# A change to a kernel

A Trainium2 kernel in raw Bass. Each change is traced through the code before it is run; then its result is given, and at the end why.

## The inputs

From the reference program:

~~~python
kernel_name = 'mk_xattn_ffn_d2_seqx_r8_c8e7ea'
~~~

The reference program's inputs, by name, type and shape:

~~~text
x: float32 [8, 128, 256]
ctx_2048: float32 [8, 128, 256]
L0_xattn_ssm_kernel: float32 [16, 256]
L0_xattn_D: float32 [16]
L0_ffn_Wr: float32 [256, 8]
L0_ffn_Wg: float32 [8, 256, 256]
L0_ffn_Wu: float32 [8, 256, 256]
L0_ffn_Wd: float32 [8, 256, 256]
L1_xattn_theta_w: float32 [64, 128]
L1_xattn_theta_b: float32 [64]
L1_xattn_phi_w: float32 [64, 128]
L1_xattn_phi_b: float32 [64]
L1_xattn_g_w: float32 [64, 128]
L1_xattn_g_b: float32 [64]
L1_xattn_ln_gamma: float32 [64, 256]
L1_xattn_ln_beta: float32 [64, 256]
L1_xattn_out_w: float32 [128, 64]
L1_xattn_out_b: float32 [128]
L1_ffn_gate_w: float32 [32, 256]
L1_ffn_w11: float32 [32, 128, 256]
L1_ffn_w33: float32 [32, 128, 256]
L1_ffn_w22: float32 [32, 256, 128]
L1_ffn_sw1: float32 [256, 256]
L1_ffn_sw2: float32 [256, 256]
L1_ffn_sw3: float32 [256, 256]
~~~

## The kernel

This version passes the check below. Parts that the changes do not touch are left out, as marked.

~~~python
from contextlib import ExitStack
import concourse.bass as bass
from concourse import mybir
P = 128
B, S, D = 8, 128, 256
TOK = B * S
KB = D // P
HALF = TOK // 2
HEADS, HD = 16, 8
PAIRS = HD * HD
KPAD = P - 1 + D + 1
UP_W = 2 * D
LAT = 64
E0, UNITS0 = 8, 16
E1, UNITS1 = 32, 34
GROUPS, GSIZE, TOPG, TOPK1 = 8, 4, 4, 6
ROUTE_SCALE = 2.5
SWIGLU_LIMIT = 7.0
EPS = 1e-5
TILES, TILE = (3, 2), (104, 112)
CHUNK = tuple(c * t for c, t in zip(TILES, TILE))
TOPK = (2, TOPK1)
EXPERTS = (E0, E1)
UPE = (2, 1)
MAXC = tuple(-(-(TOK * k // c + e) * u // 4) * 4 // u for k, e, u, c in zip(TOPK, EXPERTS, UPE, CHUNK))
ROW0 = (0, MAXC[0] * CHUNK[0])
PER_TURN = tuple(4 // u for u in UPE)
ADDED = tuple(e - t for e, t in zip(EXPERTS, PER_TURN))
PRE = ((0, 0), (11, 23))
PRES = PRE[1][1] - PRE[1][0]
FIXED_CHUNKS = tuple(a - t for a, t in zip(ADDED, PER_TURN))
BUFS = 3
EARLY, INIT1 = 24, 12
TOEPS = 4
ROW = D + 4
NOWHERE = 1 << 24
LOWEST = -3.0e38
TAKEN = 9.0
PAD = -5.0
def build(nc, x_d, ctx_d, ctxr_d, filt_d, skip_d, wr_d, up0_d, down0_d, theta_d, theta_b_d, phi_d, phi_b_d, g_d, g_b_d,
          gamma_d, beta_d, outw_d, outb_d, gate_d, up1_d, down1_d, out_d, filt_s, rows_s, y0_s, y1_s):
    f32, f32r, i32 = mybir.dt.float32, mybir.dt.float32r, mybir.dt.int32
    ACT = mybir.ActivationFunctionType
    ALU = mybir.AluOpType
    AX = mybir.AxisListType
    def view(t, offset, dims):
        base = t[:]
        return bass.AP(base.tensor, base.offset + offset, [list(base.ap[0])] + [list(d) for d in dims])
    with ExitStack() as stack:
# ... lines 50 to 65 left out
        hT_hi = sb("hT_hi", [P, KB, TOK], f32r)
        hT_lo = sb("hT_lo", [P, KB, TOK], f32r)
# ... lines 68 to 70 left out
        up_raw = [sb(f"up_raw{i}", [P, UP_W]) for i in range(4)]
        down_raw = [sb(f"down_raw{i}", [P, D]) for i in range(4)]
        w_hi = [sb(f"w_hi{i}", [P, UP_W], f32r) for i in range(2)]
        w_lo = [sb(f"w_lo{i}", [P, UP_W], f32r) for i in range(2)]
# ... lines 75 to 94 left out
        before = sb("before", [P, P])
# ... lines 96 to 99 left out
        slot_i = sb("slot_i", [P, TOPK1, B], i32)
# ... lines 101 to 110 left out
        ids = sb("ids", [P, TOPK1 - BUFS, B], i32)
        experts_i = [sb(f"experts_i{i}", [1, MAXC[1]], i32) for i in range(2)]
        more_f = sb("more_f", [1, 1])
        more_i = [sb(f"more_i{i}", [1, 1], i32) for i in range(2)]
# ... lines 115 to 145 left out
        def pre_home(e):
            own, e = PRES - 4, e - PRE[1][0]
# ... lines 148 to 152 left out
        def scoped(name, shape, dt=f32):
            return scope.enter_context(nc.sbuf_tensor(name, shape, dt))
        ctxr_sb = scoped("ctxr_sb", [P, KB, B, P])
        toep = [scoped(f"toep{i}", [P, D]) for i in range(TOEPS)]
        kv = [scoped(f"kv{i}", [P, KB, B * PAIRS]) for i in range(2)]
        qT = scoped("qT", [P, HEADS, KB, B * HD])
        prod = [scoped(f"prod{i}", [P, KB * B, HD, HD]) for i in range(2)]
        scope.close()
        phT = scoped("phT", [LAT, B, D])
        gx = scoped("gx", [P, B, KB, LAT])
        prob = [scoped(f"prob{i}", [P, KB, D]) for i in range(2)]
        probT = [scoped(f"probT{i}", [P, KB, D]) for i in range(2)]
        tx = scoped("tx", [LAT, B, D])
        scope.close()
        up_copy = [scoped(f"up_copy{i}", [P, HALF]) for i in range(2)]
        silu_g = [scoped(f"silu_g{i}", [P, HALF]) for i in range(2)]
# ... lines 169 to 175 stand in the diff
        banks = stack.enter_context(nc.psum_tensor("banks", [P, 8 * 512], f32))
        bank = [banks[:, i * 512:(i + 1) * 512] for i in range(8)]
        filt_in, ctx_in, par_in, rw_in = (sem(n) for n in (
            "filt_in", "ctx_in", "par_in", "rw_in"))
        x_in = [sem(f"x_in{i}") for i in range(2)]
        ctxr_in = sem("ctxr_in")
        filt_summed, filt_out = sem("filt_summed"), sem("filt_out")
        toep_in = [sem(f"toep_in{i}") for i in range(TOEPS)]
        pool_made, dve_consts = sem("pool_made"), sem("dve_consts")
        IDENT_MADE, EMPTY_MADE, HALF_MADE, ONES_MADE, POOL_CONSTS = 2, 4, 5, 6, 7
        dve_step = sem("dve_step")
# ... lines 187 to 201 left out
        y_in_done = [[sem(f"y_in_done{k}_{i}") for i in range(4 if k else 2)] for k in range(3)]
# ... lines 203 to 206 left out
        class Ffn:
            def __init__(self, n):
                self.up_in = [sem(f"up_in{n}_{i}") for i in range(4)]
                self.down_in = [sem(f"down_in{n}_{i}") for i in range(4)]
                self.rows_in = [sem(f"rows_in{n}_{i}") for i in range(4 // UPE[n])]
                self.sent = [sem(f"sent{n}_{i}") for i in range(4 // UPE[n])]
                (self.w_hi_made, self.w_split, self.xT_turned, self.x_hi_made, self.x_split, self.up_done,
                 self.silu_made, self.hid_made, self.down_done, self.y_made, self.ticked) = (
                    sem(f"{name}{n}") for name in (
                        "w_hi_made", "w_split", "xT_turned", "x_hi_made", "x_split", "up_done", "silu_made",
                        "hid_made", "down_done", "y_made", "ticked"))
# ... lines 218 to 231 left out
        up_d, down_d, y_s = [up0_d, up1_d], [down0_d, down1_d], [y0_s, y1_s]
        MAXT = [MAXC[n] * UPE[n] // 4 for n in range(2)]
        MINT = [EXPERTS[n] * UPE[n] // 4 for n in range(2)]
        FIXED = [MINT[n] - 2 for n in range(2)]
        def step_slot(i, r, ahead):
            return (r + ahead) % 4, i + (r + ahead) // 4
        def chunk_of(n, i, r, ahead):
            t = r + ahead
            if UPE[n] == 1:
                return 4 * i + t, True, True, t % 4, i + t // 4
            return 2 * i + t // 2, t % 2 == 0, t % 2 == 1, (t // 2) % 2, i + t // 4
        def run_steps(eng, n, step):
            for i in range(FIXED[n]):
                for r in range(4):
                    step(i, r, i == 0, False)
            turns, more = load_turns(eng, n)
            with eng.Fori(FIXED[n], more + (MINT[n] - 1)) as i:
                for r in range(4):
                    step(i, r, False, False)
# ... lines 251 to 256 stand in the diff
            eng.wait_ge(table_made, n + 1)
            more = eng.value_load(more_i[n][0:1, 0:1], min_val=0, max_val=MAXT[n] - MINT[n])
            return more + MINT[n], more
        BY_DVE, LATE_ACT = (4, 5), (6, 7)
        def wait_normed(eng, k, batches):
            eng.wait_ge(normed[1], 6 * k + min(batches, 4) + max(batches - 6, 0))
            if batches > 4:
# ... lines 264 to 271 stand in the diff
            return bank[2 + par][:, 0:KB * CHUNK[1]].rearrange("p (k c) -> p k c", k=KB)
        def y_home(n, par, t):
            first = 6 * 512 if n == 0 else (4 + par) * 512
            return banks[0:TILE[n], first + t * D:first + (t + 1) * D]
        def is_pre(n, c):
            return isinstance(c, int) and PRE[n][0] <= c < PRE[n][1]
        def weights_in(f, n, kind, c, slot, filled):
            if is_pre(n, c):
                return pre_in, 32 * PRES
            skipped = 0 if isinstance(c, int) and c < PRE[n][0] else (PRE[n][1] - PRE[n][0]) // 4
            return (f.up_in, f.down_in)[kind][slot], 16 * (filled - skipped) + 16
        def up_home(n, c, slot):
            return pre_home(c)[:, 0:UP_W] if is_pre(n, c) else up_raw[slot][:]
        def down_home(n, c, slot):
            return pre_home(c)[:, UP_W:UP_W + D] if is_pre(n, c) else down_raw[slot][:]
# ... lines 287 to 296 left out
        def _(sp):
# ... lines 298 to 305 left out
            def load_toeplitz(h):
                src = bass.AP(filt_s.tensor, filt_s.offset + h * KPAD, [[1, P], [1, D]])
# ... lines 308 to 311 left out
            chunk_rows = [rows_s[ROW0[n]:ROW0[n] + MAXC[n] * CHUNK[n]] for n in range(2)]
            rows_v = [chunk_rows[n].rearrange("(c p) w -> p c w", p=TILE[n]) for n in range(2)]
            def empty_rows(n, chunk, count):
                sp.dma_start(rows_v[n][:, chunk * TILES[n]:(chunk + count) * TILES[n]],
                             empty[0:TILE[n]].unsqueeze(1).to_broadcast([TILE[n], count * TILES[n], ROW]))\
# ... lines 317 to 327 left out
            for n in range(2):
                f, upe = ffns[n], UPE[n]
                if n == 1:
# ... lines 331 to 335 left out
                    for e in range(*PRE[1]):
                        if e == PRE[1][1] - 4:
                            sp.wait_ge(ctx_added, 1)
                            sp.wait_ge(th_done, 4)
                        if e == PRE[1][1] - 2:
                            sp.wait_ge(sc_done, B)
                        sp.dma_start(pre_home(e)[:, 0:UP_W], up1_d[e]).then_inc(pre_in, 16)
                        sp.dma_start(pre_home(e)[:, UP_W:UP_W + D], down1_d[e]).then_inc(pre_in, 16)
# ... lines 344 to 348 left out
                rows = chunk_rows[n].rearrange("(c t p) w -> c p t w", t=TILES[n], p=TILE[n])
                def units(i, r, last):
                    ahead = 2 // upe
                    if isinstance(i, int):
                        c = chunk_of(n, i, r, 0)[0]
                        return c, c + ahead, c + ahead
                    if last:
                        t = r // upe
                        return ADDED[n] + t, ADDED[n] + t + ahead, MAXC[n] - PER_TURN[n] + t + ahead
                    c = chunk_of(n, i, r, 0)[0]
                    code = sp.value_load(experts_i[n][0:1, bass.ds(c - FIXED_CHUNKS[n], 1)], min_val=0,
                                         max_val=MAXC[n] * EXPERTS[n] ** 2 - 1)
                    return code % EXPERTS[n], (code // EXPERTS[n]) % EXPERTS[n], code // EXPERTS[n] ** 2
                def of_unit(w, e, part):
                    if isinstance(e, int):
                        return w[n][e * upe + part]
                    return w[n][bass.ds(e * upe + part, 1)].squeeze(0)
                def rows_of(c):
                    return rows[c] if isinstance(c, int) else rows[bass.ds(c, 1)].squeeze(0)
                def load(dst, src, done):
                    sp.dma_start(dst, src).then_inc(done, 16)
                for r in range(2):
                    if r < 2 // upe:
                        wait_sent(r)
                        load(rowbuf[r][0:TILE[n], 0:TILES[n]], rows_of(r), f.rows_in[r])
                    if not is_pre(n, r):
                        load(up_raw[r][:], of_unit(up_d, r // upe, r % upe), f.up_in[r])
                held = [None]
                def step(i, r, first, last):
                    s = 4 * i + r
                    if r % upe == 0:
                        held[0] = units(i, r, last)
                    here, later, region = held[0]
                    own, own_later = (upe == 1 and is_pre(n, s + t) for t in (0, 2))
                    down_src = None if own else of_unit(down_d, here, r % upe)
                    if first and not own:
# ... lines 385 to 387 left out
                    if not (last and r >= 2):
                        c, first_unit, _, cslot, _ = chunk_of(n, i, r, 2)
                        slot, _ = step_slot(i, r, 2)
                        up_src, rows_src = None if own_later else of_unit(up_d, later, r % upe), rows_of(region)
                        if not first:
                            sp.wait_ge(f.w_split, s - 1)
                        elif r >= 2:
                            sp.wait_ge(f.w_split, r - 1)
                            if upe == 1:
                                sp.wait_ge(f.x_split, r - 1)
                            else:
                                sp.wait_ge(f.x_split, 1)
                        if first and first_unit:
                            wait_sent(c)
                        if first_unit:
                            load(rowbuf[cslot][0:TILE[n], 0:TILES[n]], rows_src, f.rows_in[cslot])
                        if not own_later:
                            load(up_raw[slot][:], up_src, f.up_in[slot])
                    if not first and not own:
                        sp.wait_ge(f.down_done, s - 3)
                        load(down_raw[r][:], down_src, f.down_in[r])
                def load_y(k):
# ... lines 410 to 413 left out
                    for i in range(parts):
                        sp.dma_start(y_in[k][:, w * i:w * i + w],
                                     y_s[n][k * TOK + w * i * P:k * TOK + (w * i + w) * P]
                                     .rearrange("(b p) d -> p b d", p=P)).then_inc(y_in_done[k % 3][i], 16)
                per_turn = 4 // upe
                early = TOPK[n] - per_turn
                turns = run_steps(sp, n, step)
                if early:
                    for slot in range(per_turn):
                        sp.wait_ge(f.sent[slot], 16 * TILES[n] * (turns - 1))
                    for k in range(early):
                        load_y(k)
                for slot in range(per_turn):
                    sp.wait_ge(f.sent[slot], 16 * TILES[n] * turns)
                    load_y(early + slot)
# ... lines 429 to 434 left out
        def _(pool):
# ... lines 436 to 441 left out
            nc.gpsimd.memset(empty[:, D + 1:D + 2].bitcast(i32), NOWHERE).then_inc(pool_made, 1)
            nc.gpsimd.memset(minus_half[:], -0.5).then_inc(pool_made, 1)
            def power(k):
                for g in range(2):
                    bs = slice(4 * g, 4 * g + 4)
# ... lines 447 to 471 left out
            for n in range(2):
                c, first, last, add = CHUNK[n], ADDED[n], MAXC[n] - PER_TURN[n], EXPERTS[n] - PER_TURN[n]
                for table, step, base, base_last in ((main_row[n], c, 0, last * c),
                                                     (jump_row[n], -c, (first - 1) * c, (first - 1 - last) * c)):
# ... lines 476 to 480 left out
            nc.gpsimd.iota(staged[:, :, :, D + 1].bitcast(i32), pattern=[[P, B], [TOK, BUFS]], base=0,
# ... lines 482 to 486 left out
            for n in range(2):
                f = ffns[n]
                if n == 1:
                    for u in range(2):
                        pool.wait_ge(s_w_hi, u + 1)
                        nc.gpsimd.tensor_tensor(w_lo[u][:], up_raw[u][:], w_hi[u][:].bitcast(f32), ALU.subtract)\
# ... lines 493 to 508 left out
                    .then_inc(nth_made, 1)
                pool.wait_ge(rows_init, 16 * (HEADS // 2 - 1 + (EARLY, MAXC[1])[n] // INIT1))
                for k in range(TOPK[n]):
                    pool.wait_ge(slots_made, n * TOPK[0] + k + 1)
                    for b in range(B):
                        if k == 0:
                            pool.wait_ge(h_staged, n * B + b + 1)
                        nc.gpsimd.indirect_dma_start(
                            out=rows_s, out_offset=bass.IndirectOffsetOnAxis(ap=slot_i[:, k, b:b + 1], axis=0),
                            in_=staged[:, b, k % BUFS, :], in_offset=None).then_inc(rows_sent[k], 16)
                def send(i, r, ahead):
# ... lines 520 to 526 stand in the diff
                    if not isinstance(c, int) or c == fixed:
                        nc.gpsimd.tensor_tensor(tick[:], ident[0:1, 0:1], ident[0:1, 0:1], ALU.mult)\
# ... lines 529 to 542 stand in the diff
                    pool.wait_ge(ctx_in, 16)
                    nc.gpsimd.tensor_tensor(x_sb[:], x_sb[:], ctx_sb[:], ALU.add).then_inc(ctx_added, 1)
                    def power2(g):
                        pool.wait_ge(var2_ready, g + 1)
                        bs = slice(4 * g, 4 * g + 4)
                        nc.gpsimd.tensor_tensor(rstd2[:, bs], veps2[:, bs], minus_half[0:LAT].to_broadcast([LAT, 4]),
                                                ALU.pow).then_inc(rstd2_ready, 1)
                    def gamma(c):
                        pool.wait_ge(z_made, 2 * c + 2)
                        chunk = tx[:, 2 * c:2 * c + 2]
                        nc.gpsimd.tensor_tensor(chunk, chunk, gamma_sb[:].unsqueeze(1).to_broadcast([LAT, 2, D]),
# ... lines 554 to 566 left out
        def _(act):
# ... lines 568 to 575 left out
            def normalise_group(k, g):
                act.wait_ge(shift_ready, 2 * k + g + 1)
                for b in (LATE_ACT if g else range(4)):
                    nc.scalar.activation(h_sb[:, b], x_sb[:, b], ACT.Identity, bias=shift[:, b:b + 1],
                                         scale=rstd[:, b:b + 1]).then_inc(normed[1], 1)
            def load_table(func, place):
                nc.scalar.activation(idle[:, place:place + 1], ident[0:1, 0:1], func)
# ... lines 583 to 585 left out
            for n, w in enumerate((wr_sb, gate_sb)):
                nc.scalar.activation(rw[n][:, :, 0:EXPERTS[n]], w[:], ACT.Copy).then_inc(rw_hi_made, 1)
            act.wait_ge(pool_made, IDENT_MADE)
            for c in range(4):
                act.wait_ge(att_turned, c + 1)
                for blk in range(KB):
                    src = bank[c][:].rearrange("p (b k h i) -> p k b h i", b=2, k=KB, i=HD)[:, blk]
                    dst = qT[:, :, blk].rearrange("p h (b i) -> p b h i", i=HD)[:, 2 * c:2 * c + 2]
                    last = nc.scalar.activation(dst, src, ACT.Copy)
                last.then_inc(q_copied, 1)
            for n in range(2):
                f, ne = ffns[n], EXPERTS[n]
                load_table((ACT.Exp, ACT.Sigmoid)[n], 2 * n)
                if n == 1:
                    act.wait_ge(s_up_in, 64)
                    for u in range(2):
                        nc.scalar.activation(w_hi[u][:], up_raw[u][:], ACT.Copy).then_inc(s_w_hi, 1)
                for c in range(4):
# ... lines 604 to 607 left out
                    nc.scalar.activation(hT_hi[:, k, half * HALF:(half + 1) * HALF], bank[c][:], ACT.Copy)\
                        .then_inc(hT_hi_made, 1)
                for c in range(2):
                    act.wait_ge(lgT_done, 2 * n + c + 1)
                    nc.scalar.activation(up_copy[c][0:2 * ne, :], bank[4 + c][0:2 * ne, :], ACT.Copy)\
# ... lines 613 to 619 left out
                def shared_silu(q):
# ... lines 621 to 623 left out
                    nc.scalar.activation(silu_g[q % 2][:], bank[4][:], ACT.Silu).then_inc(s_silu, 1)
                    act.wait_ge(s_u_done, q + 1)
                    nc.scalar.activation(up_copy[q % 2][:], bank[5][:], ACT.Copy).then_inc(s_u_copied, 1)
                for b in range(B):
# ... lines 628 to 630 left out
                    nc.scalar.activation(staged[:, b, 0:copies, 0:D],
                                         h_sb[:, b].unsqueeze(1).to_broadcast([P, copies, D]), ACT.Copy)\
                        .then_inc(h_staged, 1)
                if n == 0:
                    load_table(ACT.Silu, 1)
                if n == 1:
                    shared_silu(2)
                    shared_silu(3)
                    for c in range(4):
                        act.wait_ge(s_down, 4)
                        half, k = c % 2, c // 2
                        nc.scalar.activation(yT[:, k, half * HALF:(half + 1) * HALF], bank[c][:], ACT.Copy)\
                            .then_inc(yT_copied, 1)
                def high_parts(i, r, ahead):
                    c, first_unit, _, cslot, _ = chunk_of(n, i, r, ahead)
# ... lines 646 to 657 stand in the diff
                        return
                    act.wait_ge(f.down_done, 4 * i + r + ahead + 1)
# ... lines 660 to 680 stand in the diff
                for c in range(4):
                    act.wait_ge(th_done, c + 1)
                    nc.scalar.activation(thT[0:LAT, 2 * c:2 * c + 2].rearrange("p b t -> p (b t)"), bank[c][0:LAT, :],
                                         ACT.Identity, bias=theta_b[:]).then_inc(th_copied, 1)
                normalise_group(2, 0)
                normalise_group(2, 1)
                for c in range(4):
                    act.wait_ge(ph_done, c + 1)
                    nc.scalar.activation(phT[:, 2 * c:2 * c + 2].rearrange("p b t -> p (b t)"), bank[4 + c][0:LAT, :],
                                         ACT.Identity, bias=phi_b[:]).then_inc(ph_copied, 1)
                def exps(b):
# ... lines 692 to 699 left out
                def copy_pT(b):
# ... lines 701 to 703 left out
                    nc.scalar.activation(probT[b % 2][:].rearrange("p k t -> p (k t)"), bank[6 + b % 2][:], ACT.Copy)\
                        .then_inc(pT_copied, 1)
                def copy_tx(b):
                    act.wait_ge(tx_done, b + 1)
                    nc.scalar.activation(tx[:, b], bank[2 + b % 2][0:LAT, 0:D], ACT.Copy).then_inc(tx_copied, 1)
                def spread_out(g):
                    act.wait_ge(shift_made, g + 1)
                    for b in range(4 * g, 4 * g + 4):
                        nc.scalar.activation(tx[:, b], tx[:, b], ACT.Identity, scale=rstd2[:, b:b + 1],
# ... lines 713 to 731 left out
        def _(dve):
# ... lines 733 to 745 left out
            def variances(k, g):
# ... lines 747 to 749 left out
                bs = slice(4 * g, 4 * g + 4)
                nc.vector.tensor_scalar(veps[:, bs], mv[:, bs, 1], EPS, None, ALU.add).then_inc(var_ready, 1)
            def shifts1(k, g):
                bs = slice(4 * g, 4 * g + 4)
# ... lines 754 to 756 left out
            def norm_step(k, q):
# ... lines 758 to 761 left out
                elif q == 3:
                    variances(k, 1)
                    shifts1(k, 1)
                    for b in BY_DVE:
                        nc.vector.tensor_scalar(h_sb[:, b, :], x_sb[:, b, :], mv[:, b, 0:1], rstd[:, b:b + 1],
                                                ALU.subtract, ALU.mult).then_inc(normed[0], 1)
            def split_rows(n, c):
                dve.wait_ge(hT_hi_made, 4 * n + c + 1)
                half, k = c // 2, c % 2
                cols = slice(half * HALF, (half + 1) * HALF)
                nc.vector.tensor_tensor(hT_lo[:, k, cols], bank[c][:], hT_hi[:, k, cols].bitcast(f32),
                                        ALU.subtract).then_inc(hT_lo_made, 1)
            def add_banks(turned, wait, first_bank, added=0):
                for c in range(4):
                    dve.wait_ge(turned, wait + c)
# ... lines 777 to 795 left out
            for n, w in enumerate((wr_sb, gate_sb)):
                dve.wait_ge(rw_hi_made, n + 1)
                e = EXPERTS[n]
                nc.vector.tensor_tensor(rw[n][:, :, e:2 * e], w[:], rw[n][:, :, 0:e].bitcast(f32), ALU.subtract)\
# ... lines 800 to 824 left out
            for n in range(2):
                f, upe = ffns[n], UPE[n]
# ... lines 827 to 829 left out
                if n == 0:
# ... lines 831 to 837 left out
                    nc.vector.tensor_tensor(ex[:], logit[:, :, 0:E0], top8[:, :, 0:1].to_broadcast([P, B, E0]),
                                            ALU.subtract).then_inc(act_gate_in, 1)
# ... lines 840 to 854 left out
                else:
# ... lines 856 to 875 left out
                    for bh in range(2):
                        bs = slice(4 * bh, 4 * bh + 4)
# ... lines 878 to 906 left out
                link(nc.vector.tensor_scalar(ch, have, float(CHUNK[n]), None, ALU.is_gt))
                for more in range(2, -(-TOK // CHUNK[n])):
                    link(nc.vector.scalar_tensor_tensor(out=ch, in0=have, scalar=float(more * CHUNK[n]), in1=ch,
# ... lines 910 to 913 left out
                link(nc.vector.scalar_tensor_tensor(out=jump[:, 0:ne], in0=before_e, scalar=float(CHUNK[n]),
                                                    in1=jump_row[n][:], op0=ALU.mult, op1=ALU.add))
                link(nc.vector.scalar_tensor_tensor(out=sf, in0=within, scalar=float(CHUNK[n]),
# ... lines 917 to 921 left out
                def chunk_table():
                    ahead, per_turn, added = 2 // UPE[n], PER_TURN[n], float(ADDED[n])
                    count = MAXC[n] - FIXED_CHUNKS[n]
                    no = chunk_no[:, FIXED_CHUNKS[n]:MAXC[n] + ahead]
                    expert, extra, tail = (t[:, 0:count + ahead] for t in (expert_f, extra_f, is_last))
                    ends, over = ends_f[:, 0:ne], past[:, 0:count + ahead, 0:ne]
                    link(nc.vector.tensor_scalar(ends, ce[0:1], added, None, ALU.add))
                    link(nc.vector.tensor_tensor(over, ends.unsqueeze(1).to_broadcast([1, count + ahead, ne]),
                                                 no.unsqueeze(2).to_broadcast([1, count + ahead, ne]), ALU.is_le))
# ... lines 931 to 941 left out
                    link(nc.vector.scalar_tensor_tensor(out=extra, in0=no, scalar=last_f[:], in1=expert,
                                                        op0=ALU.subtract, op1=ALU.subtract))
# ... lines 944 to 950 left out
                    link(nc.vector.scalar_tensor_tensor(out=extra[:, ahead:], in0=extra[:, ahead:], scalar=float(ne),
                                                        in1=expert[:, ahead:], op0=ALU.mult, op1=ALU.add))
                    link(nc.vector.scalar_tensor_tensor(out=experts_i[n][:, 0:count], in0=extra[:, ahead:],
# ... lines 954 to 956 left out
                def shared_hid(q):
# ... lines 958 to 960 left out
                    nc.vector.tensor_tensor(hid[q % 2][:], silu_g[q % 2][:], up_copy[q % 2][:], ALU.mult)\
                        .then_inc(s_hid, 1)
                for k in range(TOPK[n]):
# ... lines 964 to 970 left out
                    if k >= BUFS:
                        dve.wait_ge(rows_sent[k - BUFS], 16 * B * (2 if k - BUFS < TOPK[0] else 1))
                        link(nc.vector.tensor_copy(staged[:, :, k - BUFS, D + 1].bitcast(i32), ids[:, k - BUFS]))
                    for values, buf in ((sf, pick[0]), (g[:], pick[1])):
                        pk = buf[:, :, 0:ne]
                        link(nc.vector.scalar_tensor_tensor(out=pk, in0=nth[:, :, 0:ne], scalar=float(k + 1),
                                                            in1=values, op0=ALU.is_equal, op1=ALU.mult))
                        if values is sf:
                            link(nc.vector.tensor_reduce(slot_k[:], pk, AX.X, ALU.add))
                            link(nc.vector.tensor_scalar(slot_i[:, k, :], slot_k[:], float(ROW0[n]), None,
                                                         ALU.add))
                        else:
                            nc.vector.tensor_reduce(staged[:, :, k % BUFS, D], pk, AX.X, ALU.add).then_inc(slots_made, 1)
                if n == 1:
                    add_banks(y_turned, 1, 4)
                def low_parts(i, r, ahead):
                    c, first_unit, _, cslot, _ = chunk_of(n, i, r, ahead)
# ... lines 988 to 1025 stand in the diff
                for k in range(TOPK[n]):
                    parts = PARTS[n][k]
                    w = B // parts
                    for i in range(parts):
                        dve.wait_ge(y_in_done[k % 3][i], y_loaded(n, k, i))
                        if k:
                            of_before = PARTS[n][k - 1]
                            dve.wait_ge(y_in_used, used(n, k - 1) + i * of_before // parts + 1)
                        part = x_sb[:, w * i:w * i + w]
                        nc.vector.tensor_tensor(part, part, y_in[k][:, w * i:w * i + w], ALU.add)\
                            .then_inc(x_added if k == last_k else y_in_used, 1)
# ... lines 1037 to 1067 left out
                def spread_rows(g):
                    bs = slice(4 * g, 4 * g + 4)
                    dve.wait_ge(mean_done, g + 1)
                    link(nc.vector.tensor_copy(mean_all[:, bs], bank[1][0:LAT, 16 * g:16 * g + 4]))
                    link(nc.vector.tensor_tensor(dev[:, bs], mv2[:, bs, 0], mean_all[:, bs], ALU.subtract))
                    link(nc.vector.tensor_tensor(dev[:, bs], dev[:, bs], dev[:, bs], ALU.mult))
                    nc.vector.tensor_tensor(spread[:, bs], dev[:, bs], mv2[:, bs, 1], ALU.add).then_inc(dev_in, 1)
                def variance(g):
                    bs = slice(4 * g, 4 * g + 4)
# ... lines 1077 to 1079 left out
                def shifts(g):
                    bs = slice(4 * g, 4 * g + 4)
# ... lines 1082 to 1127 left out
        def _(pe):
# ... lines 1129 to 1158 left out
            def three_passes(out, w, xs, start, stop):
                (wh, wl), (xh, xl) = w, xs
                nc.tensor.matmul(out, wh, xh, start=start, stop=False)
                nc.tensor.matmul(out, wh, xl, start=False, stop=False)
                return nc.tensor.matmul(out, wl, xh, start=False, stop=stop)
            for n in range(2):
                f, ne, upe = ffns[n], EXPERTS[n], UPE[n]
# ... lines 1166 to 1174 left out
                for half in range(2):
                    pe.wait_ge(hT_lo_made, 4 * n + 2 * half + 2)
                    cols = slice(half * HALF, (half + 1) * HALF)
                    for k in range(KB):
                        for x in (hT_hi, hT_lo):
                            last = nc.tensor.matmul(bank[4 + half][0:2 * ne, :], rw[n][:, k], x[:, k, cols],
                                                    start=(k == 0 and x is hT_hi), stop=(k == KB - 1 and x is hT_lo))
# ... lines 1182 to 1188 left out
                def shared_up(q):
                    u, half = q // 2, q % 2
                    pe.wait_ge(s_w_split, u + 1)
                    cols = slice(half * HALF, (half + 1) * HALF)
                    for m, done in enumerate((s_g_done, s_u_done)):
                        if q:
                            pe.wait_ge((s_silu, s_u_copied)[m], q)
                        for k in range(KB):
                            wc = slice((m * KB + k) * P, (m * KB + k + 1) * P)
                            last = three_passes(bank[4 + m][:], (w_hi[u][:, wc], w_lo[u][:, wc]),
                                                (hT_hi[:, k, cols], hT_lo[:, k, cols]), k == 0, k == KB - 1)
                        last.then_inc(done, 1)
                def shared_down(q):
                    u, half = q // 2, q % 2
                    pe.wait_ge(s_hid, q + 1)
                    for k in range(KB):
                        last = nc.tensor.matmul(bank[2 * k + half][:], down_raw[u][:, k * P:(k + 1) * P],
                                                hid[q % 2][:], start=(u == 0), stop=(u == 1))
# ... lines 1207 to 1234 left out
                def turn_rows(i, r, ahead):
                    c, first_unit, _, slot, filled = chunk_of(n, i, r, ahead)
                    if not first_unit:
                        return
                    pe.wait_ge(f.rows_in[slot], 16 * filled + 16)
                    for t in range(TILES[n]):
                        for k in range(KB):
                            last = nc.tensor.transpose(turned(n, slot % 2)[:, k, t * TILE[n]:(t + 1) * TILE[n]],
                                                       rowbuf[slot][0:TILE[n], t, k * P:(k + 1) * P],
                                                       ident[0:TILE[n], 0:TILE[n]])
                    last.then_inc(f.xT_turned, 1)
                def up(i, r, first):
                    s = 4 * i + r
# ... lines 1248 to 1263 stand in the diff
                    c, first_unit, last_unit, cslot, _ = chunk_of(n, i, r, ahead)
                    slot, filled = step_slot(i, r, ahead)
                    pe.wait_ge(f.hid_made, s + 1)
                    pe.wait_ge(*weights_in(f, n, 1, c, slot, filled))
                    back = (1, 2)[n]
                    if first_unit and not (isinstance(c, int) and c < back):
# ... lines 1270 to 1294 stand in the diff
                pe.wait_ge(ctx_in, 16)
                pe.wait_ge(f.hid_made, 4 * turns)
                for c in range(4):
                    nc.tensor.matmul(bank[c][0:LAT, :], theta_sb[:],
                                     ctx_sb[:, 2 * c:2 * c + 2].rearrange("p b t -> p (b t)"), start=True, stop=True)\
                        .then_inc(th_done, 1)
                for c in range(4):
                    if c == 0:
                        pe.wait_ge(x_added, X_FFN0)
                    wait_normed(pe, 2, 2 * c + 2)
# ... lines 1305 to 1376 left out
def kernel(x, ctx_2048, L0_xattn_ssm_kernel, L0_xattn_D, L0_ffn_Wr, L0_ffn_Wg, L0_ffn_Wu, L0_ffn_Wd,
# ... lines 1378 to 1390 left out
    up0 = np.concatenate([by_hidden(halves(wg)), by_hidden(halves(wu))], axis=2)
# ... lines 1392 to 1399 left out
    arrays = {
# ... lines 1401 to 1408 left out
        "gate": arr(np.asarray(L1_ffn_gate_w).T), "up1": arr(np.concatenate([gate1, up1], axis=2)),
# ... lines 1410 to 1416 left out
    scratch = [nc.dram_tensor(name, shape, f32, kind="Internal").ap() for name, shape in (
        ("filt_s", (HEADS, KPAD)), ("rows_s", (ROW0[1] + MAXC[1] * CHUNK[1], ROW)),
# ... lines 1419 to 1422 left out
~~~

## The check

Each version is built for the chip and then run in the instruction-level simulator with its race detector on. The run must end, and the outputs must be finite and agree with the reference within bounds. A version can fail by a data race, a semaphore race, a deadlock, NaN or inf, wrong values, a read of memory that it has not written, or a refusal by the build. The simulator fills memory that was never written with NaN and refuses most reads of bytes that still belong to an earlier tile.

## Change 1, to the kernel above

~~~diff
--- before.py
+++ after.py
@@ -169,7 +169,7 @@
         hid = [scoped(f"hid{i}", [P, HALF]) for i in range(2)]
         rowbuf = [scoped(f"rowbuf{i}", [P, TILES[i // 2], ROW]) for i in range(4)]
         meta = [scoped(f"meta{i}", [P, TILES[i // 2], 2]) for i in range(4)]
-        place = [scoped(f"place{i}", [P, TILES[i // 2]], i32) for i in range(4)]
+        place = [scoped(f"place{i}", [P, TILES[i // 2], 2]) for i in range(4)]
         xT_hi = [scoped(f"xT_hi{i}", [P, KB * CHUNK[0]], f32r) for i in range(2)]
         xT_lo = [scoped(f"xT_lo{i}", [P, KB * CHUNK[0]], f32r) for i in range(2)]
         y_sb = [scoped(f"y_sb{i}", [P, TILES[i // 2], D]) for i in range(4)]
@@ -251,6 +251,9 @@
             for r in range(4):
                 step(more + (MINT[n] - 1), r, False, True)
             return turns
+        BEHIND, HOMES = (1, 2), (2, 4)
+        def early(i):
+            return isinstance(i, int) and i < 2
         def is_zero(count):
             return isinstance(count, int) and count == 0
         def load_turns(eng, n):
@@ -264,8 +267,22 @@
                 eng.wait_ge(normed[0], 2 * k + min(batches - 4, 2))
         def gate_up(n, r):
             if n == 0:
-                return bank[2 * r], bank[2 * r + 1]
-            return bank[r][:, 0:CHUNK[1]], bank[r][:, CHUNK[1]:2 * CHUNK[1]]
+                return bank[2 * (r % 2)], bank[2 * (r % 2) + 1]
+            home = bank[(0, 1, 6, 7)[r]]
+            return home[:, 0:CHUNK[1]], home[:, CHUNK[1]:2 * CHUNK[1]]
+        def split_weights(n, r):
+            if n == 0 or r < 2:
+                return w_hi[r % 2][:], w_lo[r % 2][:]
+            cols = slice((r - 2) * UP_W, (r - 1) * UP_W)
+            return hT_hi[:, 0, cols], hT_lo[:, 0, cols]
+        def split_x(n, slot):
+            if n == 0 or slot < 2:
+                return xT_hi[slot % 2][:, 0:KB * CHUNK[n]], xT_lo[slot % 2][:, 0:KB * CHUNK[n]]
+            cols = slice((slot - 2) * HALF, (slot - 2) * HALF + KB * CHUNK[1])
+            return hT_hi[:, 1, cols], hT_lo[:, 1, cols]
+        def of_slot(buf, n, r):
+            first = 0 if n == 0 else r // 2 * CHUNK[1]
+            return buf[r % 2][:, first:first + CHUNK[n]]
         def turned(n, par):
             if n == 0:
                 return banks[:, 4 * 512:6 * 512].rearrange("p (k c) -> p k c", k=KB)[:, :, 0:CHUNK[0]]
@@ -520,7 +537,7 @@
                     c, _, last_unit, slot, _ = chunk_of(n, i, r, ahead)
                     if not last_unit:
                         return
-                    fixed = 4 * FIXED[n] // UPE[n] - 2
+                    fixed = 4 * FIXED[n] // UPE[n] - (2, 1 + BEHIND[1])[n]
                     if not isinstance(c, int):
                         pool.wait_ge(f.ticked, c)
                     pool.wait_ge(f.y_made, c + 1)
@@ -529,14 +546,15 @@
                             .then_inc(f.ticked, fixed + 1 if isinstance(c, int) else 1)
                     for t in range(TILES[n]):
                         nc.gpsimd.indirect_dma_start(
-                            out=y_s[n], out_offset=bass.IndirectOffsetOnAxis(ap=place[slot][0:TILE[n], t:t + 1], axis=0),
+                            out=y_s[n], out_offset=bass.IndirectOffsetOnAxis(ap=place[slot][0:TILE[n], t, 1:2].bitcast(i32), axis=0),
                             in_=y_sb[slot][0:TILE[n], t, :], in_offset=None, bounds_check=TOPK[n] * TOK - 1,
                             oob_is_err=False).then_inc(f.sent[slot], 16)
                 def step(i, r, first, last):
-                    if not (first and r == 0):
-                        send(i, r, -1)
+                    if not (first and r < BEHIND[n]):
+                        send(i, r, -BEHIND[n])
                 turns = run_steps(pool, n, step)
-                send(turns, 0, -1)
+                for back in range(BEHIND[n], 0, -1):
+                    send(turns, 0, -back)
                 if n == 0:
                     power(2)
                     wait_normed(pool, 2, B)
@@ -646,12 +664,12 @@
                     if first_unit:
                         act.wait_ge(f.xT_turned, c + 1)
                         par = cslot % 2
-                        nc.scalar.activation(xT_hi[par][:, 0:KB * CHUNK[n]].rearrange("p (k c) -> p k c", k=KB),
+                        nc.scalar.activation(split_x(n, cslot)[0].rearrange("p (k c) -> p k c", k=KB),
                                              turned(n, par), ACT.Copy)\
                             .then_inc(f.x_hi_made, 1)
                     slot, filled = step_slot(i, r, ahead)
                     act.wait_ge(*weights_in(f, n, 0, c, slot, filled))
-                    nc.scalar.activation(w_hi[slot % 2][:], up_home(n, c, slot), ACT.Copy).then_inc(f.w_hi_made, 1)
+                    nc.scalar.activation(split_weights(n, slot)[0], up_home(n, c, slot), ACT.Copy).then_inc(f.w_hi_made, 1)
                 def take_y(i, r, ahead):
                     c, _, last_unit, slot, _ = chunk_of(n, i, r, ahead)
                     if not last_unit:
@@ -660,21 +678,28 @@
                     for t in range(TILES[n]):
                         last = nc.scalar.activation(y_sb[slot][0:TILE[n], t],
                                                     y_home(n, slot % 2, t),
-                                                    ACT.Copy, scale=meta[slot][0:TILE[n], t, 0:1])
+                                                    ACT.Copy, scale=place[slot][0:TILE[n], t, 0:1])
                     last.then_inc(f.y_made, 1)
                 high_parts(0, 0, 0)
                 high_parts(0, 1, 0)
+                def silu(i, r):
+                    act.wait_ge(f.up_done, 4 * i + r + 1)
+                    nc.scalar.activation(of_slot(silu_g, n, r), gate_up(n, r)[0][:, 0:CHUNK[n]], ACT.Silu)\
+                        .then_inc(f.silu_made, 1)
                 def step(i, r, first, last):
-                    s = 4 * i + r
-                    act.wait_ge(f.up_done, s + 1)
-                    nc.scalar.activation(silu_g[r % 2][:, 0:CHUNK[n]], gate_up(n, r % 2)[0][:, 0:CHUNK[n]], ACT.Silu)\
-                        .then_inc(f.silu_made, 1)
-                    if not (last and r >= 2):
+                    rows_first = n == 1 and not early(i)
+                    if rows_first and not (last and r >= 2):
                         high_parts(i, r, 2)
-                    if not (first and r == 0):
+                    silu(i, r)
+                    if n == 1 and not (first and r < BEHIND[n]):
+                        take_y(i, r, -BEHIND[n])
+                    if not rows_first and not (last and r >= 2):
+                        high_parts(i, r, 2)
+                    if n == 0 and not (first and r == 0):
                         take_y(i, r, -1)
                 turns = run_steps(act, n, step)
-                take_y(turns, 0, -1)
+                for back in range(BEHIND[n], 0, -1):
+                    take_y(turns, 0, -back)
                 if n == 1:
                     continue
                 act.wait_ge(par_in, 160)
@@ -988,38 +1013,39 @@
                     if first_unit:
                         dve.wait_ge(f.x_hi_made, c + 1)
                         par = cslot % 2
-                        if not (isinstance(c, int) and c < 4 // upe):
-                            dve.wait_ge(f.y_made, c - 4 // upe + 1)
                         nc.vector.tensor_copy(meta[cslot][0:TILE[n], 0:TILES[n]],
                                               rowbuf[cslot][0:TILE[n], 0:TILES[n], D:D + 2])
-                        cols = slice(0, KB * CHUNK[n])
-                        nc.vector.tensor_tensor(xT_lo[par][:, cols].rearrange("p (k c) -> p k c", k=KB), turned(n, par),
-                                                xT_hi[par][:, cols].bitcast(f32).rearrange("p (k c) -> p k c", k=KB),
+                        high, low = split_x(n, cslot)
+                        nc.vector.tensor_tensor(low.rearrange("p (k c) -> p k c", k=KB), turned(n, par),
+                                                high.bitcast(f32).rearrange("p (k c) -> p k c", k=KB),
                                                 ALU.subtract).then_inc(f.x_split, 1)
                     slot, _ = step_slot(i, r, ahead)
                     dve.wait_ge(f.w_hi_made, 4 * i + r + ahead + 1)
-                    nc.vector.tensor_tensor(w_lo[slot % 2][:], up_home(n, c, slot), w_hi[slot % 2][:].bitcast(f32),
-                                            ALU.subtract).then_inc(f.w_split, 1)
+                    high, low = split_weights(n, slot)
+                    nc.vector.tensor_tensor(low, up_home(n, c, slot), high.bitcast(f32), ALU.subtract)\
+                        .then_inc(f.w_split, 1)
                 low_parts(0, 0, 0)
                 low_parts(0, 1, 0)
                 def step(i, r, first, last):
                     s = 4 * i + r
                     _, _, last_unit, cslot, filled = chunk_of(n, i, r, 0)
+                    rows_first = n == 1 and not early(i)
+                    if rows_first and not (last and r >= 2):
+                        low_parts(i, r, 2)
                     dve.wait_ge(f.silu_made, s + 1)
                     if last_unit:
                         if not is_zero(filled):
                             dve.wait_ge(f.sent[cslot], 16 * TILES[n] * filled)
-                        nc.vector.tensor_copy(place[cslot][0:TILE[n], 0:TILES[n]],
-                                              meta[cslot][0:TILE[n], 0:TILES[n], 1].bitcast(i32))
-                    up_v, sg = gate_up(n, r % 2)[1][:, 0:CHUNK[n]], silu_g[r % 2][:, 0:CHUNK[n]]
-                    out = hid[r % 2][:, 0:CHUNK[n]]
+                        nc.vector.tensor_copy(place[cslot][0:TILE[n], 0:TILES[n]], meta[cslot][0:TILE[n], 0:TILES[n]])
+                    up_v, sg = gate_up(n, r)[1][:, 0:CHUNK[n]], of_slot(silu_g, n, r)
+                    out = of_slot(hid, n, r)
                     if n == 0:
                         ins = nc.vector.scalar_tensor_tensor(out=out, in0=sg, scalar=SWIGLU_LIMIT, in1=up_v,
                                                              op0=ALU.min, op1=ALU.mult)
                     else:
                         ins = nc.vector.tensor_tensor(out, sg, up_v, ALU.mult)
                     ins.then_inc(f.hid_made, 1)
-                    if not (last and r >= 2):
+                    if not rows_first and not (last and r >= 2):
                         low_parts(i, r, 2)
                 turns = run_steps(dve, n, step)
                 last_k = TOPK[n] - 1
@@ -1248,16 +1274,15 @@
                     c, _, _, cslot, _ = chunk_of(n, i, r, 0)
                     pe.wait_ge(f.w_split, s + 1)
                     pe.wait_ge(f.x_split, c + 1)
-                    if not (first and r < 2):
-                        pe.wait_ge(f.hid_made, s - 1)
-                    par = cslot % 2
+                    if not (first and r < HOMES[n]):
+                        pe.wait_ge(f.hid_made, s - HOMES[n] + 1)
+                    (wh, wl), (xh, xl) = split_weights(n, r), split_x(n, cslot)
                     for m in range(2):
                         for k in range(KB):
                             wc = slice((m * KB + k) * P, (m * KB + k + 1) * P)
-                            last = three_passes(gate_up(n, r % 2)[m][:, 0:CHUNK[n]],
-                                                (w_hi[r % 2][:, wc], w_lo[r % 2][:, wc]),
-                                                (xT_hi[par][:, k * CHUNK[n]:(k + 1) * CHUNK[n]],
-                                                 xT_lo[par][:, k * CHUNK[n]:(k + 1) * CHUNK[n]]), k == 0, k == KB - 1)
+                            xc = slice(k * CHUNK[n], (k + 1) * CHUNK[n])
+                            last = three_passes(gate_up(n, r)[m][:, 0:CHUNK[n]], (wh[:, wc], wl[:, wc]),
+                                                (xh[:, xc], xl[:, xc]), k == 0, k == KB - 1)
                     last.then_inc(f.up_done, 1)
                 def down(i, r, ahead):
                     s = 4 * i + r + ahead
@@ -1270,25 +1295,34 @@
                         pe.wait_ge(f.y_made, c - back + 1)
                     for t in range(TILES[n]):
                         last = nc.tensor.matmul(y_home(n, cslot % 2, t),
-                                                hid[slot % 2][:, t * TILE[n]:(t + 1) * TILE[n]], down_home(n, c, slot),
+                                                of_slot(hid, n, slot)[:, t * TILE[n]:(t + 1) * TILE[n]],
+                                                down_home(n, c, slot),
                                                 start=first_unit and t % 2 == 0, stop=last_unit and t in (1, TILES[n] - 1),
                                                 skip_group_check=True)
                     last.then_inc(f.down_done, 1)
                 turn_rows(0, 0, 0)
                 if upe == 1:
                     turn_rows(0, 1, 0)
+                def turn_later(i, r):
+                    c, first_unit, _, _, _ = chunk_of(n, i, r, 2)
+                    back = (1, 2)[n]
+                    if first_unit and not (isinstance(c, int) and c < back):
+                        pe.wait_ge(f.x_split, c - back + 1)
+                    turn_rows(i, r, 2)
                 def step(i, r, first, last):
+                    rows_first = n == 1 and not early(i)
+                    if rows_first and not (last and r >= 2):
+                        turn_later(i, r)
                     up(i, r, first)
-                    if not (last and r >= 2):
-                        c, first_unit, _, _, _ = chunk_of(n, i, r, 2)
-                        back = (1, 2)[n]
-                        if first_unit and not (isinstance(c, int) and c < back):
-                            pe.wait_ge(f.x_split, c - back + 1)
-                        turn_rows(i, r, 2)
-                    if not (first and r == 0):
+                    if n == 1 and not (first and r < BEHIND[n]):
+                        down(i, r, -BEHIND[n])
+                    if not rows_first and not (last and r >= 2):
+                        turn_later(i, r)
+                    if n == 0 and not (first and r == 0):
                         down(i, r, -1)
                 turns = run_steps(pe, n, step)
-                down(turns, 0, -1)
+                for back in range(BEHIND[n], 0, -1):
+                    down(turns, 0, -back)
                 if n == 1:
                     continue
                 pe.wait_ge(par_in, 160)
~~~

### Trace

1. The diff, hunk by hunk.
 - `place` becomes f32 `[P, TILES, 2]`.
 - New: `BEHIND=(1,2)`, `HOMES=(2,4)`, `early`.
 - `gate_up` for n=1 uses banks 0, 1, 6, 7. `split_weights` and `split_x` put slots 2 and 3 in `hT_hi`/`hT_lo`. `of_slot` halves `silu_g`/`hid`.
 - Pool: `fixed`, the index operand from `place[..., 1:2]`, and `send` by `-BEHIND[n]`.
 - ACT: high parts, scale from `place`, reordered step, `take_y` lag.
 - DVE: the `y_made` wait is removed, `place` takes both meta words, reordered step.
 - PE: `hid_made` wait by `HOMES`, new operands, `turn_later`, `down` lag of two for n=1.

2. `place` and `meta`. Does removing `dve.wait_ge(f.y_made, ...)` expose meta? Its readers were ACT's scale and DVE's copy. Now ACT reads `place`, so only DVE touches meta. For n=0, meta[0] for chunk 2i+2 is written at r=2, after the r=1 copy. For n=1, meta[(r+2)%4] is rewritten four chunks on. `place` is rewritten only after `f.sent[cslot]` reaches 16·TILES·filled, which follows `y_made`, hence ACT's scale read. ACT's first read follows `down_done`, which follows `hid_made`, issued after the copy on DVE's queue. Index bits already went f32 to f32 through meta, so the copy adds no new conversion. Closed. Growth is 4·(3+3+2+2)=40 bytes.

3. Extents. `UP_W`=512, so the slot 2 and 3 weight halves are 0:512 and 512:1024 of TOK=1024. x for n=1 is 448 columns at 0 or 512. `of_slot` reaches 224+224=448 of 512. Gate/up of 448 columns fit one bank. All inside bounds.

4. Is hT still live when overwritten? The first write is high_parts(0,0,2), after silu(0) waits `up_done` 1. Shared-up reads precede that on PE, whose matmuls complete in program order by the Trainium skill's TensorE page, and ACT's shared_silu waited `s_u_done` for q=3. DVE's hT_lo write follows `w_hi_made`. Could the last pre homes live in hT? Their location lines are left out, but hT is refilled for n=1's router and the before-version passed reading chunks 19 to 22 after that; nothing printed places them there.

5. Banks. For n=1: gate/up 0, 1, 6, 7; turned 2, 3; y 4, 5. Disjoint. Banks 6, 7 are last read by `add_banks(y_turned, 1, 4)` on DVE, before low_parts; up(0,2) waits `w_split` 3, later on DVE. Closed.

6. Reuse in a middle step s, n=1, rows first. ACT's high part for s+2 overwrites slot (s-2)%4; its previous silu waited `up_done` s, so up(s-2) has finished. DVE's earlier `silu_made` wait gives the same. up(s) waits `hid_made` s-3, so unit s-4 has left that bank and silu_g half. hid(s) waits sent of chunk s-4, hence its down. The turned bank waits `x_split` s+1 for chunk s. The y bank waits `y_made` s-3 for down(s-2). All ordered.

7. Can the rows-first order block? At s=8 PE's turn(10) needs x_split 9, made by DVE in step 6 as low_parts(8), and rows_in from SP step 8, which needs w_split 7. SP's own wait in step 7 is down_done 4, met by PE step 5. Everything needed is earlier. No cycle. SP's local `early` is a number, but SP never calls the outer function.

8. Pool ticks. `MINT[1]`=8, `FIXED[1]`=6, fixed=24-3=21. The last static send is i=5, r=3: 20+3-2=21, adding 22. The first dynamic one is c=4·6-2=22, waiting 22. It matches. For n=0: fixed=2, then c=3 waits 3. It matches.

9. Does the same lag hold for PE's weight choice? `down(i, r, -BEHIND[n])` computes `c` by chunk_of, then `weights_in(f, n, 1, c, slot, filled)` and `down_home(n, c, slot)`. Both rest on `is_pre`, which requires `isinstance(c, int) and PRE[n][0] <= c < PRE[n][1]`, with `PRE[1]`=(11, 23). So chunks 11 to 22 have down weights in pre_home. The static steps i=0..5 reach, at i=5, r=3, down chunk 21. Chunk 22 falls to the first trip of `eng.Fori(FIXED[n], ...)`, i=6, r=0: c=4·i-2 is a loop expression, not an int. Under the old lag of 1 that first dynamic down was chunk 23, just outside PRE.

10. What happens for chunk 22. `is_pre` is False. slot=(0-2)%4=2, filled=i-1=5, skipped=12//4=3. The wait is `down_in[2]` >= 16·(5-3)+16=48. SP loads to down_raw[2]: chunks 2, 6, 10, three loads, 48. Chunks 14, 18, 22 are own, so `down_src = None` and no load. The wait is therefore met by chunk 10's load and does not hang.

11. Which bytes are read? `down_raw[slot][:]` with slot 2. The next load there is chunk 26, for which SP waits `f.down_done, s - 3`=23, that is, after down of chunk 22. So no race: down_raw[2] still holds chunk 10's weights. They are written and finite. The product uses expert 10's down matrix for chunk 22, whereas SP's static units give here=22.

12. Does anything repair or skip it? The Fori runs from 6 to more+7 with more>=0, so its first trip always runs. Chunk 23 next: slot 3, loads 3, 7, 23, wait 48, the right load. Up parts for chunk 22 are static (i=5, r=0, ahead 2), hence correct. Only down of chunk 22 goes wrong. With 1024·6/32=192 rows per expert on average and chunks of 224, chunk 22 carries many real rows, each added with a gate weight.

13. Weighing. Banks, hT reuse, place and ticks close by waits. The down-weight choice for chunk 22 is wrong on every schedule, with satisfied waits, ordered accesses and finite data. The forecast is a run that ends with outputs off for tokens routed to expert 22.

Verdict before the run: it gives wrong values (chance of passing: 4 in 100).

### Result

The version failed with a data race.

~~~text
RaceCondition: Single-core race (core 0)
WRITE(meta0) without proper synchronization with prior op READ(meta0) which is DVE instruction #170, but this WRITE is only synchronized with DVE instructions through #169.
Prior Instruction I-2577 : DVE TensorCopy wait:S[silu_made0]>=2 out=[dt.float32@place0_set:[[6, 104], [1, 6]]] in=[dt.float32@meta0_set:[[6, 104], [1, 6]]] 
Current Instruction I-2584 : DVE TensorCopy wait:S[x_hi_made0]>=3 out=[dt.float32@meta0_set:[[6, 104], [1, 6]]] in=[dt.float32@rowbuf0_set+256:[[780, 104], [260, 3], [1, 2]]] 
~~~

## Trying a fix

The message sets DVE #170, the `place[0]` copy that reads `meta0` after `silu_made0>=2`, against the `meta0` write after `x_hi_made0>=3`. That write is the one for chunk 2. Its waits cover DVE only through #169, and the queue alone does not order the two. The change removed the `y_made` wait, which used to carry the read through `hid_made` and `down_done`. The repair can supply a wait on `hid_made`, which the instruction after the copy raises. The last unit of chunk c-4//upe gives the count upe*(c+1)-4, so 2 here, and this keeps the write free of `y_made`. Steps 9 to 12 of the trace name a second fault: chunk 22's down runs in the dynamic loop while `PRE[1]` still holds 22. The range has to end at 22 and keep twelve chunks, because `weights_in` subtracts 12//4 loads per slot.

~~~diff
--- before.py
+++ after.py
@@ -27,5 +27,5 @@
 PER_TURN = tuple(4 // u for u in UPE)
 ADDED = tuple(e - t for e, t in zip(EXPERTS, PER_TURN))
-PRE = ((0, 0), (11, 23))
+PRE = ((0, 0), (10, 22))
 PRES = PRE[1][1] - PRE[1][0]
 FIXED_CHUNKS = tuple(a - t for a, t in zip(ADDED, PER_TURN))
@@ -1014,4 +1014,6 @@
                         dve.wait_ge(f.x_hi_made, c + 1)
                         par = cslot % 2
+                        if not (isinstance(c, int) and c < 4 // upe):
+                            dve.wait_ge(f.hid_made, 4 * i + r + ahead + upe - 4)
                         nc.vector.tensor_copy(meta[cslot][0:TILE[n], 0:TILES[n]],
                                               rowbuf[cslot][0:TILE[n], 0:TILES[n], D:D + 2])
~~~

Every counted `hid_made` increment is issued on DVE before the new wait, in both step orders, so it orders the old `meta` read and cannot hang. With `PRE[1]` at 10 to 21, down reaches chunk 21 statically, and chunk 22 finds the third load of slot 2, count 48. The homes go by relative index, so space should stay equal. The risk is a left-out line tied to chunk 11, or another race that the first one hid. Chance of passing: 76 in 100.

The patched version passed the check.

The race report is gone and the check passes; the patched version was not run on a chip. The patch cures the fault: the `hid_made` wait asks for exactly the increment after the old copy. It gives up only DVE's freedom to start the refill before that instruction completes. Moving `PRE[1]` keeps twelve homes and the lag of two. The try overstates why: `weights_in` computes what it subtracts from `PRE`, so its counts need a range that ends no later than 22 and whose length is a multiple of four, not twelve chunks in particular. No run tested that hunk alone, and no run showed its fault.

## Why change 1 failed

The detector's report gives the rule here: on DVE, a later write needs a semaphore chain or an explicit drain that covers the same engine's earlier read. The chain left over came through PE: `up` for s=2 asks for `hid_made` 1, `w_split` 3 and `x_split` 2, all raised in DVE's step s=0. The wait for `hid_made` 2 sits in `down`, after that turn. Before the change, `y_made` 1 followed it.

On a chip this pair is likely harmless. The Trainium skill's VectorE page says an unheld next op can start early, but the queue is strict FIFO and three DVE ops intervene. Its measurement that one intervening op removes staleness concerns read-after-write, so the inference is not a measurement.

The trace in hindsight. Step 2 went wrong. It says ACT now reads `place`, "so only DVE touches meta", and rests on the chunk 2 write coming "after the r=1 copy". That took issue order on one engine as sufficient for write-after-read. Its line for n=1, "rewritten four chunks on", leaves the same gap in the rows-first steps from s=10: the `meta` write for chunk s+2 is preceded only by `hid_made` s-2 and `x_split` s+1, while the copy in step s-2 comes after that `x_split` and before `hid_made` s-1, which the patched version waits for.

Steps 9 to 12 recount correctly, but the fault they find was not shown by a run, since the race came first. Unlike the missing order in meta, it would give wrong values on a chip as well. The patched version does not have it: `PRE` = (10, 22) ends the homes at chunk 21, the last static `down`.

Step 13's statement that accesses are ordered is false for meta. Its forecast of a run that ends with wrong outputs falls with it.

To carry over. When a change removes a wait because a buffer's last foreign reader has moved, recount which semaphore value still covers the same engine's own earlier read before its next write. When a pipeline lag grows, also recheck constants tied to where static trips end.
